# A change to a kernel

A Trainium2 kernel in Tile. Each change is traced through the code before it is run; then its result is given, and at the end why.

## The inputs

From the reference program:

~~~python
kernel_name = 'mk_conv_preact_d4_conv_nchw128_4a3cc7'
~~~

The reference program's inputs, by name, type and shape:

~~~text
x: float32 [8, 128, 64, 64]
L0_conv_conv_w: float32 [64, 64, 3, 3]
L0_conv_conv_b: float32 [64]
L0_conv_expand_w: float32 [64, 128]
L0_conv_concat_w: float32 [128, 64]
L0_conv_concat_b: float32 [64]
L0_conv_ln_g: float32 [64]
L0_conv_ln_b: float32 [64]
L0_conv_in_w: float32 [64, 256]
L0_conv_in_b: float32 [256]
L0_conv_conv1d_w: float32 [3, 128]
L0_conv_conv1d_b: float32 [128]
L0_conv_xproj_w: float32 [128, 36]
L0_conv_dt_w: float32 [4, 128]
L0_conv_dt_b: float32 [128]
L0_conv_A_log: float32 [128, 16]
L0_conv_D_ssm: float32 [128]
L0_conv_out_w: float32 [128, 64]
L0_conv_out_b: float32 [64]
L1_conv_w_down: float32 [128, 128, 9]
L1_conv_w_up: float32 [128, 128, 9]
L1_conv_w_right: float32 [128, 128, 9]
L1_conv_w_left: float32 [128, 128, 9]
L2_conv_w1: float32 [128, 128, 5, 1]
L2_conv_w3: float32 [128, 1, 3, 1]
L2_conv_w4: float32 [128, 3, 1, 8]
L3_conv_offset_w: float32 [27, 128, 3, 3]
L3_conv_offset_b: float32 [27]
L3_conv_dcn_w: float32 [128, 128, 3, 3]
L3_conv_dcn_b: float32 [128]
L3_conv_gamma: float32 [128]
L3_conv_beta: float32 [128]
~~~

## The kernel

This version passes the check below. Parts that the changes do not touch are left out, as marked.

~~~python
from contextlib import ExitStack
import numpy as np
import concourse.bass as bass
import concourse.tile as tile
from concourse import mybir
from concourse._compat import with_exitstack
from concourse.masks import make_identity
F32 = mybir.dt.float32
I32 = mybir.dt.int32
AF = mybir.ActivationFunctionType
ALU = mybir.AluOpType
PSUM = bass.MemoryType.PSUM
DRAM = bass.MemoryType.DRAM
P = 128
B, C, H, W = 8, 128, 64, 64
HW = H * W
NB2 = B // 2
GC, D, DI, N, R, KC = 64, 64, 128, 16, 4, 3
T = 512
TR = T // W
NCH = HW // T
KK = 9
SIDE = H + 3
SX = W + 4
NT = HW // P
@with_exitstack
def conv_preact_kernel(ctx: ExitStack, tc: tile.TileContext, a: dict, out: bass.AP):
# ... lines 28 to 30 left out
    const = ctx.enter_context(tc.tile_pool(name="const", bufs=1))
    dram = ctx.enter_context(tc.tile_pool(name="dram", bufs=1, space=DRAM))
    ident = const.tile([P, P], F32, name="ident")
    make_identity(nc, ident)
    gmat = const.tile([P, P], F32, name="gmat")
    nc.gpsimd.memset(gmat, 0.25)
    gview = gmat.rearrange("p (g q) -> p g q", q=4)
    nc.gpsimd.affine_select(
        out=gview, in_=gview, pattern=[[-4, 32], [0, 4]], compare_op=ALU.is_ge,
# ... lines 40 to 45 left out
    eps = const.tile([P, 1], F32, name="eps")
    nc.gpsimd.memset(eps, 1e-5)
    x1d = [dram.tile([C, HW], F32, name=f"x1d{b}") for b in range(B)]
    x2d = [dram.tile([C, HW], F32, name=f"x2d{b}") for b in range(B)]
    od = [dram.tile([C, HW], F32, name=f"od{b}") for b in range(B)]
    x3d = [dram.tile([C, HW], F32, name=f"x3d{b}") for b in range(B)]
    tables = [dram.tile([SIDE * SX, 2 * C], F32, name=f"table{b}") for b in range(B)]
    mid = [dram.tile([P // 2, T], F32, name=f"bcd{i}") for i in range(2)], [
        [[dram.tile([DI, T], F32, name=f"{n}d{i}{h}") for n in ("dt", "u")] for h in range(2)] for i in range(2)
    ]
    norm1 = const.tile([P, B, 2], F32, name="norm1")
    A, Z = range(NB2), range(NB2, B)
    norm2 = const.tile([P, B, 2], F32, name="norm2")
    st = const.tile([P, B * NCH, 6], F32, name="bn_st")
    xp = ctx.enter_context(tc.tile_pool(name="x", bufs=1))
    w1 = ctx.enter_context(tc.tile_pool(name="l1", bufs=2))
    X = xp.tile([P, HW, NB2], F32, name="X")
    layer0(tc, a, ident, gmat, x_in, x1d, mid, norm1, Layer1First(tc, a, w1, x1d, norm1, X))
    with tc.tile_pool(name="l2w", bufs=1) as wp, tc.tile_pool(name="l2", bufs=2) as w2, tc.tile_pool(
        name="l3", bufs=2
    ) as w3, tc.tile_pool(name="l12ps", bufs=1, space=PSUM) as p2, tc.tile_pool(
        name="l3ps", bufs=2, space=PSUM
    ) as p3, tc.tile_pool(name="l3pr", bufs=1, space=PSUM) as pr, tc.manual_schedule():
        bank = p2.tile([P, T], F32, name="ps_l1")
        ps_l1 = bank[:, 0 : W * NB2].rearrange("p (w b) -> p w b", b=NB2)
        add = lambda tiles, ahead, b: residual(
            tc, w1, tiles, ahead, bank, gmat, eps, x1d, x2d, X, [(i, b[i]) for i in range(NB2)], norm2
        )
        first = add(lambda: w3.tile([P, Layer3.G3 * 4 * C], F32, tag="got", name="x_got", bufs=6), 4, A)
        for _ in range(NCH):
            next(first)
        two = Layer2(tc, a, ident, gmat, eps, x2d, x3d, tables, norm2, wp, w2, p2)
        three = Layer3(tc, a, ident, tables, od, st, wp, w3, p3, pr, X.rearrange("p n b -> p (n b)"))
        N = two.TICKS
        plans = {}
        for b in range(B):
            for when, what in two.plan(b).items():
                plans.setdefault(b * N + when, []).extend(what)
        ahead = []
        def spread(thread, steps, first, last):
            ahead.append((thread, steps, first, last))
        spread(first, 3 * NCH, 0, 12)
        for i in range(NB2):
            spread(load_x(tc, w1, x1d, norm1, X, i, Z[i]), NCH + 1, 4 * i, 4 * i + 4)
        n_l1 = 4 * (H - 1)
        L1A, L1Z = 18, NB2 * N - 22
        early = N - L1A
        L1R = L1Z + 40
        spread(add(lambda: w1.tile([P, T], F32, name="x1", bufs=3), 1, Z), NB2 * NCH, L1Z, L1R)
        step = propagate(tc, a, w1, ps_l1, X)
        next(step)
        kept = {}
        spread(two.keep(three.KEEP, kept), three.KEEP * NCH, B * N + 8, B * N + 72)
        taken = {}
        for n in range(min(plans), (B + 1) * N):
            b, i = n // N - 1, n % N
            if n < N:
                l1 = n >= L1A
            else:
                l1 = [(min(m, L1Z) - N) * (n_l1 - early) // (L1Z - N) for m in (n, n + 1)]
                l1 = l1[1] - l1[0]
            if l1:
                next(step)
            if b >= 0:
                three.tick(b, i, two.done, 1, n >= L1R)
            if l1:
                next(step)
            for f in plans.pop(n, ()):
                f()
            for k, (thread, steps, first, last) in enumerate(ahead):
                while first <= n and taken.get(k, 0) < -(-steps * min(n + 1 - first, last - first) // (last - first)):
                    taken[k] = taken.get(k, 0) + 1
                    next(thread)
        while three.late:
            three.tick()
        finish(tc, a, eps, od, x3d, y_out, st, const, kept, three.kept, X.rearrange("p n b -> p (n b)"))
def layer0(tc, a, ident, gmat, x_in, x1d, mid, norm1, layer1):
    nc = tc.nc
    bcd, dtu = mid
    CH = 2 * T
    CR = CH // W
    NCK = HW // CH
    with ExitStack() as ctx:
        wp = ctx.enter_context(tc.tile_pool(name="l0w", bufs=1))
        w2 = ctx.enter_context(tc.tile_pool(name="l0", bufs=2))
        pu = ctx.enter_context(tc.tile_pool(name="l0u", bufs=1, space=PSUM))
        pb = ctx.enter_context(tc.tile_pool(name="l0b", bufs=2, space=PSUM))
        py = ctx.enter_context(tc.tile_pool(name="l0y", bufs=1, space=PSUM))
        pl = ctx.enter_context(tc.tile_pool(name="l01", bufs=1, space=PSUM))
        pg = ctx.enter_context(tc.tile_pool(name="l0g", bufs=2, space=PSUM))
        def load(name, shape, *parts):
            t = wp.tile(shape, F32, name=name)
            for sl, src in parts:
                nc.sync.dma_start(t[sl], src)
            return t
        ALL, LO, HI = slice(0, P), slice(0, 64), slice(64, P)
        both = lambda src: ((LO, src), (HI, src))
        expand_t = load("expand_t", [P, D], (ALL, a["expand_t"]))
        concat_w = load("concat_w", [P, D], (ALL, a["concat_w"]))
# ... lines 145 to 153 left out
        c1_rows = w2.tile([P, KC * DI], F32, tag="xz", name="c1_rows", bufs=1)
# ... lines 155 to 163 left out
        with tc.manual_schedule():
            nc.scalar.preload_act_table_set("exp_and_others")
            nc.vector.tensor_add(out_b, out_b, concat_b)
            eps = wp.tile([P, 1], F32, name="eps0")
            nc.gpsimd.memset(eps, 1e-5)
            def ps_g(name):
                return pg.tile([P, T], F32, tag="g", name=name)
            avg = wp.tile([P, P], F32, name="avg")
# ... lines 172 to 176 left out
            ec = wp.tile([D, D], F32, name="ec")
            nc.vector.tensor_copy(ec, ps[LO, 0:D])
            row = wp.tile([D, 1], F32, name="row")
            nc.vector.reduce_sum(row, ec, axis=mybir.AxisListType.X)
            nc.vector.tensor_scalar_mul(row, row, -1.0 / D)
            ecc = wp.tile([D, D], F32, name="ecc")
# ... lines 183 to 185 left out
            cbc = wp.tile([P, 1], F32, name="cbc")
# ... lines 187 to 194 left out
            w_k = wp.tile([P, KC, DI], F32, name="w_k")
# ... lines 196 to 198 left out
            b_xc = wp.tile([DI, KC], F32, name="b_xc")
            nc.vector.tensor_copy(b_xc[:, 0:1], c1_w[:, 2:3])
            for i in (1, 2):
                nc.vector.tensor_add(b_xc[:, i : i + 1], b_xc[:, i - 1 : i], c1_w[:, 2 - i : 3 - i])
            nc.vector.tensor_scalar(b_xc, b_xc, in_b[:, 0:1], c1_b, ALU.mult, ALU.add)
            ps = ps_g("ps_dt")
            nc.tensor.matmul(ps[:, 0:DI], lhsT=xdt_t, rhs=dt_w, start=True, stop=True)
            w_dt = wp.tile([DI, DI], F32, name="w_dt")
# ... lines 207 to 209 left out
            m_y = wp.tile([P, 4, 32], F32, name="m_y")
# ... lines 211 to 216 left out
            def norm_product(mv, gm, name):
                ps = ps_g("ps_gn")
                nc.tensor.matmul(ps[:, 0:1], lhsT=gmat, rhs=mv[:, 0:1], start=True, stop=True)
                nc.vector.tensor_copy(gm, ps[:, 0:1])
                dm = w2.tile([P, 3], F32, name=f"{name}_dm")
                nc.vector.tensor_sub(dm[:, 0:1], mv[:, 0:1], gm)
                nc.vector.scalar_tensor_tensor(
                    dm[:, 1:2], dm[:, 0:1], dm[:, 0:1], mv[:, 1:2], ALU.mult, ALU.add
                )
                ps = ps_g("ps_gv")
                nc.tensor.matmul(ps[:, 0:1], lhsT=gmat, rhs=dm[:, 1:2], start=True, stop=True)
                nc.vector.tensor_copy(dm[:, 2:3], ps[:, 0:1])
                return dm[:, 2:3]
            total = B * NCK
            norm0 = {}
            S = {}
            events = {}
            variances = []
            def logs(halves):
                for e, ln in halves:
                    nc.scalar.activation(ln, e, AF.Ln, bias=1.0)
                for v, _ in variances:
                    nc.scalar.activation(v, v, AF.Ln, bias=eps)
                nc.scalar.preload_act_table_set("exp_and_others")
                for v, rs in variances:
                    nc.scalar.activation(rs, v, AF.Exp, scale=-0.5)
                variances.clear()
            def at(when, what):
                events.setdefault(when, []).append(what)
            def plan_stats(b, t0):
                st = w2.tile([P, 8, 6], F32, name="st0")
                def part(i):
                    xs = w2.tile([P, T], F32, name="x_st", bufs=3)
                    nc.sync.dma_start(xs, x_in[b][:, i * T : (i + 1) * T])
                    at_next = lambda: nc.vector.bn_stats(st[:, i, :], xs)
                    return at_next
                def done():
                    mv = w2.tile([P, 2], F32, name="mv0")
                    nc.vector.bn_aggr(mv, st.rearrange("p a s -> p (a s)"))
                    gm = w2.tile([P, 1], F32, name="gm0")
                    rs = w2.tile([P, 1], F32, name="rs0")
                    variances.append((norm_product(mv, gm, "n0"), rs))
                    norm0[b] = gm, rs
                for i in range(8):
                    box = {}
                    at(t0 + 2 * i, lambda i=i, box=box: box.update(f=part(i)))
                    at(t0 + 2 * i + 3, lambda box=box: box["f"]())
                at(t0 + 20, done)
            def plan_chunk(c):
                b, g = c // NCK, c % NCK
                r0 = g * CR
                t0 = 16 * c
                s = S[c] = {}
                lo, hi = max(0, r0 - 1), min(H, r0 + CR + 1)
                first = lo - (r0 - 1)
                n_rows = hi - lo
                def load_x():
                    s["xr"] = w2.tile([P, CR + 2, W], F32, name="xr", bufs=1)
                    nc.sync.dma_start(
                        s["xr"][:, first : first + n_rows, :], x_in[b].rearrange("p (r w) -> p r w", w=W)[:, lo:hi, :]
                    )
                def normalize():
                    gm, rs = norm0[b]
                    s["xn"] = w2.tile([P, CR + 2, W], F32, name="xn", bufs=3)
                    sl = slice(first, first + n_rows)
                    nc.vector.tensor_scalar(s["xn"][:, sl, :], s["xr"][:, sl, :], gm, rs, ALU.subtract, ALU.mult)
                def half_x(h, rows=LO):
                    return s["xn"][rows, 1 + 8 * h : 9 + 8 * h, :].rearrange("p r w -> p (r w)")
                def t_product():
                    ps = ps_g("ps_t")
                    for h, sl in enumerate((LO, HI)):
                        nc.tensor.matmul(ps[sl, :], lhsT=ecc, rhs=half_x(h), start=True, stop=True)
                    s["tc"] = w2.tile([P, T], F32, name="tcen", bufs=1)
                    s["sq"] = w2.tile([P, T], F32, name="sq", bufs=1)
                    nc.scalar.activation(s["sq"], ps, AF.Square, bias=cbc)
                    nc.scalar.activation(s["tc"], ps, AF.Identity, bias=cbc)
                def t_var():
                    ps = ps_g("ps_var")
                    nc.tensor.matmul(ps, lhsT=avg, rhs=s["sq"], start=True, stop=True)
                    nc.scalar.copy(s["sq"], ps)
                    variances.append((s["sq"], s["sq"]))
                def t_norm():
                    q = s["q"] = w2.tile([P, KC - 1 + T], F32, name="q")
                    if g == 0:
                        nc.gpsimd.memset(q[LO, 0 : KC - 1], 0.0)
                    nc.gpsimd.tensor_mul(q[:, KC - 1 :], s["tc"], s["sq"])
                def t_edge():
                    q = s["q"]
                    if g:
                        nc.scalar.copy(q[LO, 0 : KC - 1], S[c - 1]["q"][HI, T:])
                    nc.scalar.copy(q[HI, 0 : KC - 1], q[LO, T:])
                def xs_product():
                    s["xz"] = w2.tile([DI, 6, T], F32, name="xz", bufs=1)
# ... lines 310 to 316 left out
                    for h, ps in enumerate(pss):
                        edge = KC - 1 if g == 0 and h == 0 else 0
                        x = s["xz"][:, h]
                        nc.scalar.activation(x[:, edge:], ps[:, edge:], AF.Identity, bias=b_xc[:, 2:3])
                        for i in range(edge):
                            nc.scalar.activation(
                                x[:, i : i + 1], ps[:, i : i + 1], AF.Identity, bias=b_xc[:, i : i + 1]
                            )
                def z_product():
                    pss = [ps_g("ps_z") for _ in range(2)]
                    for ps, sl in zip(pss, (LO, HI)):
                        nc.tensor.matmul(ps, lhsT=in_w[sl, DI:], rhs=s["q"][sl, KC - 1 :], start=True, stop=True)
                    for h, ps in enumerate(pss):
                        nc.scalar.activation(s["xz"][:, 2 + h], ps, AF.Identity, bias=in_b[:, 1:2])
                def silu():
                    act = w2.tile([DI, 4, T], F32, name="act")
                    nc.scalar.activation(act, s["xz"][:, 0:4], AF.Silu)
                    nc.scalar.preload_act_table_set("exp_and_others")
                    s["xc"], s["zs"] = act[:, 0:2], act[:, 2:4]
                def v_product(h):
                    if h == 0:
                        s["e"], s["rv"], s["w"] = (s["xz"][:, 2 * i : 2 * i + 2] for i in range(3))
                    ps = ps_g("ps_v")
                    nc.tensor.matmul(ps, lhsT=w_dt, rhs=s["xc"][:, h], start=True, stop=True)
                    nc.scalar.activation(s["e"][:, h], ps, AF.Abs, bias=dt_b)
                    nc.scalar.activation(s["rv"][:, h], ps, AF.Relu, bias=dt_b)
                def v_exp():
                    nc.scalar.activation(s["e"], s["e"], AF.Exp, scale=-1.0)
                def v_round():
                    nc.vector.tensor_scalar(s["w"], s["e"], 1.0, 1.0, ALU.add, ALU.subtract)
                def v_rest():
                    nc.gpsimd.tensor_sub(s["w"], s["e"], s["w"])
                def v_log():
                    logs([(s["e"], s["e"])])
                def v_sum(h):
                    w, dt = s["w"][:, h], s["rv"][:, h]
                    nc.gpsimd.tensor_add(w, w, s["e"][:, h])
                    nc.gpsimd.tensor_add(dt, w, dt)
                    nc.gpsimd.tensor_mul(w, dt, s["xc"][:, h])
                def v_store(h):
                    for k, t in enumerate((s["rv"], s["w"])):
                        nc.sync.dma_start(dtu[c % 2][h][k], t[:, h])
                def bc_product():
                    ps = ps_g("ps_bc")
                    for h in range(2):
                        nc.tensor.matmul(
                            ps[32 * h : 32 * h + 32], lhsT=xproj_w[:, R:], rhs=s["xc"][:, h], start=True, stop=True
                        )
                    bc = w2.tile([2 * 2 * N, T], F32, name="bc_n", bufs=1)
                    nc.scalar.copy(bc, ps[0 : 2 * 2 * N])
                    nc.sync.dma_start(bcd[c % 2], bc)
                def bc_spread(h):
                    b_in = s["b_in"] = w2.tile([P, T], F32, tag="tcen", name="b_in", bufs=1)
                    s["C", h] = w2.tile([P, T], F32, name="C")
                    for i, t in enumerate((b_in, s["C", h])):
                        at = 32 * h + N * i
                        nc.sync.dma_start(t, bcd[c % 2][at : at + N, :].unsqueeze(1).to_broadcast([N, 8, T]))
                def b_copy(h):
                    s["B", h] = pb.tile([P, T], F32, name="ps_b")
                    nc.scalar.copy(s["B", h], s["b_in"])
                def y_gate(h):
                    y = s["y", h] = w2.tile([DI, T], F32, name="y")
                    nc.vector.scalar_tensor_tensor(y, s["xc"][:, h], d_ssm, s["ps_y", h], ALU.mult, ALU.add)
                def y_mul(h):
                    y = s["y", h]
                    nc.gpsimd.tensor_mul(y, y, s["zs"][:, h])
                taps = [4] + [k for k in range(9) if k != 4]
                def conv_taps(ks):
                    if 4 in ks:
                        s["ps_c"] = ps_g("ps_c")
                        s["res"] = w2.tile([P, 2, T], F32, name="res", bufs=1)
# ... lines 388 to 399 left out
                    if taps[-1] in ks:
                        for h, sl in enumerate((HI, LO)):
                            nc.scalar.activation(
                                s["res"][HI, h], s["ps_c"][sl], AF.Relu, bias=conv_b[sl]
                            )
                def y_product():
                    ps = ps_g("ps_o")
                    for h, sl in enumerate((LO, HI)):
                        nc.tensor.matmul(ps[sl], lhsT=ec, rhs=half_x(h), start=True, stop=False)
                    for h, sl in enumerate((LO, HI)):
                        nc.tensor.matmul(ps[sl], lhsT=out_w, rhs=s["y", h], start=False, stop=True)
                    for h, sl in enumerate((LO, HI)):
                        nc.scalar.activation(s["res"][LO, h], ps[sl], AF.Relu, bias=out_b[sl])
                def out_load(h):
                    s["xo", h] = w2.tile([P, T], F32, tag="x_st", name="x_o", bufs=3)
                    at = g * CH + h * T
                    nc.sync.dma_start(s["xo", h], x_in[b][:, at : at + T])
                def out_add(h):
                    res = s["res"][:, h]
                    nc.gpsimd.tensor_add(res, res, s["xo", h])
                def out_store(h):
                    at = g * CH + h * T
                    nc.sync.dma_start(x1d[b][:, at : at + T], s["res"][:, h])
                def out_stats():
                    if g == 0:
                        s["st"] = w2.tile([P, 8, 6], F32, name="st1")
                    else:
                        s["st"] = S[c - 1]["st"]
                    for h in range(2):
                        nc.vector.bn_stats(s["st"][:, 2 * g + h, :], s["res"][:, h])
                def out_norm():
                    mv = w2.tile([P, 2], F32, name="mv1")
                    nc.vector.bn_aggr(mv, s["st"].rearrange("p a s -> p (a s)"))
                    variances.append((norm_product(mv, norm1[:, b, 0:1], "n1"), norm1[:, b, 1:2]))
                def also(f, *args):
                    return lambda: f(*args)
                at(t0 - 33, load_x)
                at(t0 - 27, normalize)
                at(t0 - 26, t_product)
# ... lines 439 to 458 left out
                at(t0 - 9, v_rest)
                at(t0 - 8, v_log)
                for i, ks in enumerate((taps[0:3], taps[3:5], taps[5:7], taps[7:9])):
                    at(t0 + 12 + i, also(conv_taps, ks))
                at(t0 + 20, y_product)
                for h in range(2):
                    at(t0 + 18 + h, also(out_load, h))
                    at(t0 + 21 + h, also(out_add, h))
                    at(t0 + 22 + h, also(out_store, h))
                at(t0 + 24, out_stats)
                if g == NCK - 1:
                    at(t0 + 28, out_norm)
            def where(i):
                return i // 16, i // 8 % 2, i // 2 % 4, 2 * (i % 2)
            steps = {}
            def spread(i, k, t):
                c, h, r, j0 = where(i)
                for j in (0, 1):
                    d = 32 * (j0 + j) + 8 * r
                    src = dtu[c % 2][h][k][d : d + 8, :]
                    nc.sync.dma_start(t[:, j], src.unsqueeze(0).to_broadcast([N, 8, T]))
            def step_dt(i):
                steps[i] = {"da": w2.tile([P, 2, T], F32, name="da", bufs=5)}
                spread(i, 0, steps[i]["da"])
            def step_u(i):
                steps[i]["hb"] = w2.tile([P, 2, T], F32, name="hb", bufs=6)
                spread(i, 1, steps[i]["hb"])
            def step_decay(i):
                _, _, r, j0 = where(i)
                da = steps[i]["da"]
                for j in (0, 1):
                    nc.scalar.activation(da[:, j], da[:, j], AF.Exp, scale=a_neg[:, r, j0 + j : j0 + j + 1])
            def step_scan(i):
                c, h, r, j0 = where(i)
                s, st = S[c], steps[i]
                if r == 0 and j0 == 0:
                    s["carry", h] = w2.tile([P, 4, 4], F32, name="carry")
                hb = st["hb"]
                ub = pu.tile([P, 2, T], F32, name="ps_ub")
                nc.vector.tensor_mul(ub, hb, s["B", h].unsqueeze(1).to_broadcast([P, 2, T]))
                for j in (0, 1):
                    if h:
                        start = s["carry", 0][:, r, j0 + j : j0 + j + 1]
                    elif c % NCK:
                        start = S[c - 1]["carry", 1][:, r, j0 + j : j0 + j + 1]
                    else:
                        start = 0.0
                    nc.vector.tensor_tensor_scan(
                        hb[:, j, :], st["da"][:, j, :], ub[:, j, :], start, ALU.mult, ALU.add
                    )
            def step_carry(i):
                c, h, r, j0 = where(i)
                nc.gpsimd.tensor_copy(S[c]["carry", h][:, r, j0 : j0 + 2], steps[i]["hb"][:, :, T - 1])
            def step_weigh(i):
                c, h, r, j0 = where(i)
                hb = steps[i]["hb"]
                nc.gpsimd.tensor_mul(hb, hb, S[c]["C", h].unsqueeze(1).to_broadcast([P, 2, T]))
            def round_sum(i):
                c, h, r, _ = where(i)
                if r == 0:
                    S[c]["ps_y", h] = py.tile([DI, T], F32, name="ps_y")
                for j in range(4):
                    nc.tensor.matmul(
                        S[c]["ps_y", h][32 * j : 32 * j + 32, :],
                        lhsT=m_y[:, r, :],
                        rhs=steps[i + j // 2]["hb"][:, j % 2, :],
                        start=(r == 0), stop=(r == 3),
                    )
            n_steps = 16 * total
            layer1.begin(16 * NCK, n_steps // 2 + 38, pl.tile([P, T], F32, name="ps_l1"))
            for c in range(total):
                plan_chunk(c)
                if c % NCK == 0:
                    plan_stats(c // NCK, 16 * c - 64)
            for i in range(min(events), n_steps + 60):
                if 0 <= i < n_steps:
                    step_scan(i)
                layer1.add(i)
                if 0 <= i + 4 < n_steps:
                    step_dt(i + 4)
                if i % 2 and 0 <= i - 3 < n_steps:
                    round_sum(i - 3)
                if 0 <= i + 3 < n_steps:
                    step_u(i + 3)
                if 0 <= i + 2 < n_steps:
                    step_decay(i + 2)
                if 0 <= i - 1 < n_steps:
                    step_carry(i - 1)
                    step_weigh(i - 1)
                for what in events.pop(i, ()):
                    what()
                layer1.products(i)
            layer1.rest()
            logs([])
def run(thread):
    for _ in thread:
        pass
class Layer1First:
    def __init__(self, tc, a, wp, x1d, norm1, X):
        self.tc, self.a, self.wp, self.x1d, self.norm1, self.X = tc, a, wp, x1d, norm1, X
    def begin(self, batch, first, bank):
        ps = bank[:, 0 : W * NB2].rearrange("p (w b) -> p w b", b=NB2)
        self.steps = propagate(self.tc, self.a, self.wp, ps, self.X)
        self.batch, self.first = batch, first
        self.loads, self.open = {}, False
        for i in range(NB2):
            self.loads[batch * (i + 1) + 26] = load_x(self.tc, self.wp, self.x1d, self.norm1, self.X, i, i)
        next(self.steps)
    def add(self, i):
        if self.open:
            next(self.steps)
            self.open = False
    def products(self, i):
        for first, thread in self.loads.items():
            if i >= first:
                next(thread, None)
        if i >= self.first:
            self.open = next(self.steps, None) is not None
    def rest(self):
        run(self.steps)
def load_x(tc, pool, x1d, norm1, X, i, b):
    nc = tc.nc
    gm, rs = norm1[:, b, 0:1], norm1[:, b, 1:2]
    shift = pool.tile([P, 1], F32, name="shift")
    nc.vector.scalar_tensor_tensor(shift, gm, -1.0, rs, ALU.mult, ALU.mult)
    x = None
    for s in range(0, HW + T, T):
        last, x = x, None
        if s < HW:
            x = pool.tile([P, T], F32, name="x1", bufs=3)
            nc.sync.dma_start(x, x1d[b][:, s : s + T])
        if last is not None:
            nc.scalar.activation(X[:, s - T : s, i], last, AF.Identity, bias=shift, scale=rs)
        yield 1
def propagate(tc, a, wp, ps, X):
    nc = tc.nc
    K, PAD = 9, 4
    for name in ("w_down", "w_up", "w_right", "w_left"):
        w = wp.tile([P, K, P], F32, tag="w_dir", name=name, bufs=1)
        nc.sync.dma_start(w, a[name])
        if name == "w_down":
            yield 0
        order = "p (h w) b -> p h w b" if name in ("w_down", "w_up") else "p (h w) b -> p w h b"
        v = X.rearrange(order, w=W)
        reverse = name in ("w_up", "w_left")
        for s in range(1, H):
            cur = H - 1 - s if reverse else s
            prev = cur + 1 if reverse else cur - 1
            for k in [PAD] + [k for k in range(K) if k != PAD]:
                c0, c1 = max(0, PAD - k), min(W, W + PAD - k)
                nc.tensor.matmul(
                    ps[:, c0:c1, :],
                    lhsT=w[:, k, :],
                    rhs=v[:, prev, c0 + k - PAD : c1 + k - PAD, :],
                    start=(k == PAD),
                    stop=(k == K - 1),
                )
            yield 1
            nc.vector.scalar_tensor_tensor(v[:, cur], ps, 0.0, v[:, cur], ALU.max, ALU.add)
            yield 2
def group_norm(tc, pool, ps, gmat, eps, st):
    nc = tc.nc
    mv = pool.tile([P, 2], F32, name="gn_mv")
    nc.vector.bn_aggr(mv, st.rearrange("p a s -> p (a s)"))
    yield
    nc.tensor.matmul(ps[:, 0:1], lhsT=gmat, rhs=mv[:, 0:1], start=True, stop=True)
    yield
    n = pool.tile([P, 4], F32, name="gn", bufs=4)
    gm, rs, shift, dm = (n[:, i : i + 1] for i in range(4))
    nc.vector.tensor_copy(gm, ps[:, 0:1])
    nc.vector.tensor_sub(dm, mv[:, 0:1], gm)
    nc.vector.scalar_tensor_tensor(rs, dm, dm, mv[:, 1:2], ALU.mult, ALU.add)
    yield
    nc.tensor.matmul(ps[:, 1:2], lhsT=gmat, rhs=rs, start=True, stop=True)
    yield
    nc.scalar.activation(rs, ps[:, 1:2], AF.Sqrt, bias=eps)
    yield
    nc.vector.reciprocal(rs, rs)
    nc.vector.scalar_tensor_tensor(shift, gm, -1.0, rs, ALU.mult, ALU.mult)
    yield rs, shift
def residual(tc, pool, tiles, ahead, ps, gmat, eps, x1d, x2d, X, parts, norm2):
    nc = tc.nc
    todo = [(i, b, g) for i, b in parts for g in range(NCH)]
    x = {}
    for n in range(-ahead, len(todo)):
        if n + ahead < len(todo):
            i, b, g = todo[n + ahead]
            x[n + ahead] = tiles()[:, 0:T]
            nc.sync.dma_start(x[n + ahead], x1d[b][:, g * T : (g + 1) * T])
        if n < 0:
            continue
        i, b, g = todo[n]
        s = slice(g * T, (g + 1) * T)
        if g == 0:
            st = pool.tile([P, NCH, 6], F32, name="st2")
        nc.vector.tensor_add(x[n], x[n], X[:, s, i])
        nc.sync.dma_start(x2d[b][:, s], x[n])
        nc.vector.bn_stats(st[:, g, :], x[n])
        if g == NCH - 1:
            *_, norm = group_norm(tc, pool, ps, gmat, eps, st)
            for k in range(2):
                nc.vector.tensor_copy(norm2[:, b, k : k + 1], norm[k])
        yield
class Layer2:
    TICKS = 96
    def __init__(self, tc, a, ident, gmat, eps, x2d, x3d, tables, norm2, wp, w2, pp):
        self.tc, self.ident, self.gmat, self.eps = tc, ident, gmat, eps
        self.x2d, self.x3d, self.tables, self.norm2 = x2d, x3d, tables, norm2
        self.w2, self.pp, self.wp = w2, pp, wp
        nc = self.nc = tc.nc
        self.w1 = wp.tile([P, 5, P], F32, name="w1")
        nc.sync.dma_start(self.w1, a["w1"])
        self.w3 = wp.tile([P, 3], F32, name="w3")
        nc.sync.dma_start(self.w3, a["w3"])
        self.w4s = wp.tile([P, 3, 8], F32, name="w4s")
        nc.sync.dma_start(self.w4s, a["w4"])
        self.offw = wp.tile([P, KK, 32], F32, name="offw")
        nc.vector.memset(self.offw, 0.0)
        nc.sync.dma_start(self.offw[:, :, 0 : 3 * KK], a["offset_w"])
        self.offb = wp.tile([P, 1], F32, name="offb")
# ... lines 679 to 682 left out
        self.w4 = wp.tile([P, 3, P], F32, name="w4")
# ... lines 684 to 688 left out
        base_i = w2.tile([P, NT, 3, 3, 2], I32, tag="fi", name="base_i", bufs=1)
# ... lines 690 to 699 left out
        self.base = wp.tile([P, NT, 2 * KK], F32, name="base")
        nc.vector.tensor_copy(self.base, base_i.rearrange("p t i j c -> p t (i j c)"))
    def plan(self, b):
        nc, w2, pp = self.nc, self.w2, self.pp
        events = {}
        def at(when, f, *args):
            events.setdefault(when, []).append(lambda: f(*args))
        rows = lambda ap: ap.rearrange("p (r w) -> p r w", w=W)
        x2_rows, x3_rows = rows(self.x2d[b]), rows(self.x3d[b])
        S = {}
        def clear():
            zero = w2.tile([SIDE, 4 * C], F32, tag="x3h", name="zero", bufs=1)
            nc.vector.memset(zero, 0.0)
            tab = self.tables[b].rearrange("(y x) c -> y x c", x=SX)
            for x0 in (0, 2 + W):
                nc.sync.dma_start(tab[:, x0 : x0 + 2, :], zero.rearrange("p (x c) -> p x c", x=2))
            for y, c0, c1 in ((0, 0, 2 * C), (1, 0, C), (2 + H, 0, 2 * C)):
                nc.sync.dma_start(tab[y, 2 : 2 + W, c0:c1], zero[0:W, c0:c1])
        def x2_load(g):
            lo, hi = max(0, g * TR - 1), min(H, g * TR + TR + 3)
            S["x2", g] = w2.tile([P, TR + 4, W], F32, name="x2")
            at_ = lo - (g * TR - 1)
            nc.sync.dma_start(S["x2", g][:, at_ : at_ + hi - lo, :], x2_rows[:, lo:hi, :])
            S["in", g] = lo, hi, at_
        def x2_norm(g):
            rs, shift = (self.norm2[:, b, i : i + 1] for i in range(2))
            lo, hi, at_ = S["in", g]
            S["xn", g] = w2.tile([P, TR + 4, W], F32, name="xn2")
            sl = slice(at_, at_ + hi - lo)
            nc.scalar.activation(S["xn", g][:, sl, :], S["x2", g][:, sl, :], AF.Identity, bias=shift, scale=rs)
        def t1_rows(g, top):
            return (0, 1) if top else (g * TR + 1, min(H, g * TR + TR + 1))
        def t1_product(g, top=False):
            a0, a1 = t1_rows(g, top)
            ps = S["ps_t1"] = pp.tile([P, TR, W], F32, tag="l2a", name="ps_t1")
            for k in (2, 0, 1, 3, 4):
# ... lines 736 to 739 left out
                nc.tensor.matmul(
                    ps[:, o0 - a0 : o1 - a0, :],
                    lhsT=self.w1[:, k, :],
                    rhs=S["xn", g][:, i0 + o0 : i0 + o1, :],
                    start=(k == 2),
                    stop=(k == 4),
                )
        def t1_copy(g, top=False):
            a0, a1 = t1_rows(g, top)
            if ("t1", g) not in S:
                t1 = S["t1", g] = w2.tile([P, TR + 2, W], F32, name="t1")
                if g == 0:
                    nc.vector.memset(t1[:, 0, :], 0.0)
                else:
                    nc.scalar.copy(t1[:, 0:2, :], S["t1", g - 1][:, TR : TR + 2, :])
                if g == NCH - 1:
                    nc.vector.memset(t1[:, TR + 1, :], 0.0)
            r = 1 - g * TR
            nc.scalar.copy(S["t1", g][:, a0 + r : a1 + r, :], S["ps_t1"][:, 0 : a1 - a0, :])
        def t4_product(g):
            ps = S["t4", g] = pp.tile([P, TR, W], F32, tag="l2b", name="ps_t4")
            for k in (1, 0, 2):
                dx = 2 * (k - 1)
                c0, c1 = max(0, -dx), min(W, W - dx)
                nc.tensor.matmul(
                    ps[:, :, c0:c1],
                    lhsT=self.w4[:, k, :],
                    rhs=S["xn", g][:, 1 : 1 + TR, c0 + dx : c1 + dx],
                    start=(k == 1),
                    stop=(k == 2),
                )
        def t3_start(g):
            acc = S["acc", g] = pp.tile([P, TR, W], F32, tag="l2a", name="ps_t3")
            nc.scalar.activation(acc, S["t1", g][:, 0:TR, :], AF.Identity, scale=self.w3[:, 0:1])
        def t3_gate(g):
            acc, t1, t4 = S["acc", g], S["t1", g], S["t4", g]
            nc.vector.scalar_tensor_tensor(acc, t1[:, 1 : 1 + TR, :], self.w3[:, 1:2], acc, ALU.mult, ALU.add)
            t3 = w2.tile([P, TR, W], F32, name="t3")
            nc.vector.scalar_tensor_tensor(t3, t1[:, 2 : 2 + TR, :], self.w3[:, 2:3], acc, ALU.mult, ALU.add)
            nc.vector.tensor_mul(t4, t3, t4)
            nc.vector.tensor_add(t3, S["x2", g][:, 1 : 1 + TR, :], t4)
            S["x3", g] = t3.rearrange("p r w -> p (r w)")
            nc.sync.dma_start(self.x3d[b][:, g * T : (g + 1) * T], S["x3", g])
        def x3_stats(g):
            if g == 0:
                S["st"] = w2.tile([P, NCH, 6], F32, name="st3")
            nc.vector.bn_stats(S["st"][:, g, :], S["x3", g])
        def x3_norm_stats(n):
            if n == 0:
                ps = pp.tile([P, T], F32, tag="l2a", name="gn_ps")
                S["norm"] = group_norm(self.tc, w2, ps, self.gmat, self.eps, S["st"])
            S["n3"] = next(S["norm"])
        HR = H // 2
        def x3_load(u):
            r0 = u * HR
            lo, hi = max(0, r0 - 1), min(H, r0 + HR + 1)
            S["x3h"] = w2.tile([P, HR + 2, W], F32, name="x3h", bufs=1)
            S["at"] = slice(lo - (r0 - 1), hi - (r0 - 1))
            if u:
                nc.vector.memset(S["x3h"][:, HR + 1, :], 0.0)
            nc.sync.dma_start(S["x3h"][:, S["at"], :], x3_rows[:, lo:hi, :])
        def x3_norm():
            rs, shift = S["n3"]
            v = S["x3h"][:, S["at"], :]
            nc.scalar.activation(v, v, AF.Identity, bias=shift, scale=rs)
        def tokens(t0):
            bank = "l2b" if t0 % 4 else "l2a"
            ps = S["tok", t0] = pp.tile([P, 2, 2, P], F32, tag=bank, name="ps_tok")
            for j in range(2):
                for dy in range(2):
                    r = 1 + 2 * ((t0 + j) % (NT // 2)) + dy
                    nc.tensor.transpose(
                        ps[:, j, dy, :], S["x3h"][:, r : r + 2, :].rearrange("p r w -> p (r w)"), self.ident
                    )
        def tokens_out(t0):
            if t0 % 4 == 0:
                S["tok"] = w2.tile([P, 4, 2, C], F32, name="tok")
            tok, j0 = S["tok"], t0 % 4
            nc.scalar.copy(tok[:, j0 : j0 + 2], S.pop(("tok", t0)))
            if j0 == 0:
                return
            tab = self.tables[b].rearrange("(y x) c -> x y c", x=SX)
            t0 -= j0
# ... lines 823 to 830 left out
        def offsets(ks, u):
            if 4 in ks:
                S["off"] = pp.tile([P, TR, W], F32, tag="l2b", name="ps_off")
# ... lines 834 to 847 left out
        def offsets_copy():
            omc = S["omc"] = w2.tile([P, T], F32, tag="t3", name="omc")
            nc.scalar.activation(omc, S["off"].rearrange("p r w -> p (r w)"), AF.Identity, bias=self.offb)
        def offsets_turn():
            ps = S["ps_om"] = pp.tile([P, 4, 4, 32], F32, tag="l2a", name="ps_om")
            for m in range(4):
                nc.tensor.transpose(
                    ps[:, m].rearrange("p j o -> p (j o)"), S["omc"][:, m * P : (m + 1) * P], self.ident
                )
        def offsets_out(u):
            ps = S["ps_om"]
            if u == 0:
                S["om"] = w2.tile([P, NT, 3 * KK], F32, name="om", bufs=1)
            om = S["om"][:, u * 16 : u * 16 + 16, :].rearrange("p (j m) o -> p m j o", m=4)
            for m in range(4):
                nc.scalar.copy(om[:, m], ps[:, m, :, 0 : 3 * KK])
        def yx(ap):
            v = ap.rearrange("p t (k c) -> p t k c", c=2)
            return v[:, :, :, 0], v[:, :, :, 1]
        def tile18(name, tag=None):
            return w2.tile([P, NT, 2 * KK], F32, tag=tag or name, name=name, bufs=1)
        def positions():
            pos = S["pos"] = tile18("pos")
            nc.vector.tensor_add(pos, S["om"][:, :, 0 : 2 * KK], self.base)
            nc.vector.tensor_scalar(pos, pos, -2.0, float(H), ALU.max, ALU.min)
            S["mask"] = w2.tile([P, NT, KK], F32, name="mask", bufs=1)
            nc.scalar.activation(S["mask"], S["om"][:, :, 2 * KK :], AF.Sigmoid)
        def floors():
            fi = w2.tile([P, NT, 2 * KK], I32, name="fi", bufs=1)
            nc.vector.tensor_copy(fi, S["pos"])
            fl = S["fl"] = tile18("fl")
            nc.vector.tensor_copy(fl, fi)
            up = S["up"] = tile18("up", "fi")
            nc.vector.tensor_tensor(up, fl, S["pos"], ALU.is_gt)
            nc.vector.tensor_sub(fl, fl, up)
        def fractions():
            nc.vector.tensor_sub(S["pos"], S["pos"], S["fl"])
            nc.vector.tensor_scalar(S["up"], S["pos"], -1.0, 1.0, ALU.mult, ALU.add)
            S["wgt"] = w2.tile([P, NT, KK, 4], F32, name="wgt")
            S["idx"] = w2.tile([P, NT, KK], I32, name="idx")
            fy, fx = yx(S["fl"])
            lin = S["lin"] = w2.tile([P, NT, KK], F32, name="lin", bufs=1)
            nc.vector.scalar_tensor_tensor(lin, fy, float(SX), fx, ALU.mult, ALU.add)
            nc.vector.tensor_scalar_add(S["idx"], lin, float(2 * SX + 2))
        def weights(dy):
            lo, hi = S["up"], S["pos"]
            nc.vector.tensor_mul(S["lin"], S["mask"], yx((lo, hi)[dy])[0])
            for dx, w in enumerate((lo, hi)):
                nc.vector.tensor_mul(S["wgt"][:, :, :, 2 * dx + dy], S["lin"], yx(w)[1])
            if dy:
                self.done[b] = S["idx"], S["wgt"]
        for g in range(NCH):
            t = 4 * g
            at(t - 4, x2_load, g)
# ... lines 902 to 932 left out
        at(82, weights, 1)
        return events
    def keep(self, batches, kept):
        room = [(tag, n) for tag, n in (("x2", 1), ("xn2", 1), ("t1", 1), ("t3", 1), ("tok", 2)) for _ in range(2)]
        todo = [(b, g) for b in range(B - batches, B) for g in range(NCH)]
        for tag, n in room + [("x3h", 4)]:
            t = self.w2.tile([P, n * T], F32, tag=tag, name="x3k", bufs=1 if tag == "x3h" else 2)
            for i in range(n):
                b, g = todo.pop(0)
                kept[b, g] = t[:, i * T : (i + 1) * T]
                self.nc.sync.dma_start(kept[b, g], self.x3d[b][:, g * T : (g + 1) * T])
                yield
class Layer3:
    PAIR, G3, WT = 2, 3, 4
    KEEP = 2
    def __init__(self, tc, a, ident, tables, od, st, wp, w2, pp, pr_pool, more):
        nc = self.nc = tc.nc
        self.ident, self.tables, self.od, self.st = ident, tables, od, st
        self.w2, self.pp, self.more = w2, pp, more
        self.dcn_w = wp.tile([P, KK, P], F32, name="dcn_w")
        nc.sync.dma_start(self.dcn_w, a["dcn_w"])
        self.dcn_b = wp.tile([P, 1], F32, name="dcn_b")
        nc.sync.dma_start(self.dcn_b, a["dcn_b"])
        self.prod = pr_pool.tile([P, 2, T], F32, name="prod")
        self.samp, self.blocks, self.kept = {}, {}, {}
        self.late = {}
        self.n = 0
    def later(self, ticks, f, *args):
        self.late.setdefault(self.n + ticks, []).append(lambda: f(*args))
    def block_weights(self, done, n):
        b, t = n // (NT // self.WT), n % (NT // self.WT) * self.WT
        if n in self.blocks or b not in done:
            return
        w = self.prod[:, n % 2, self.G3 * C : self.G3 * C + self.WT * KK * 2]
        w = self.blocks[n] = w.rearrange("p (t k q) -> p t k q", k=KK, q=2)
        self.nc.scalar.copy(w, done[b][1][:, t : t + self.WT, :, 0:2])
    def gather(self, b, t, k0, done, halves, more):
        nc, G3 = self.nc, self.G3
# ... lines 971 to 976 left out
        if not more:
            got = self.w2.tile([P, G3, 4, C], F32, name="got", bufs=6)
# ... lines 979 to 999 left out
        if t % self.PAIR == self.PAIR - 1:
            self.later(4, self.convolve, b, t + 1 - self.PAIR, k0)
    def sides(self, halves, got, prod):
        nc = self.nc
        if halves == 2:
            nc.vector.tensor_add(got[:, :, 0:2, :], prod, got[:, :, 2:4, :])
        else:
            nc.vector.tensor_add(prod[:, :, 0, :], prod[:, :, 0, :], got[:, :, 2, :])
            nc.vector.tensor_add(got[:, :, 1, :], prod[:, :, 1, :], got[:, :, 3, :])
            nc.vector.tensor_add(got[:, :, 0, :], prod[:, :, 0, :], got[:, :, 1, :])
    def turn(self, halves, got, t, k0):
        nc = self.nc
        ps = self.pp.tile([P, self.G3, P], F32, name="ps_s")
        for k in range(self.G3):
            if halves == 1:
                nc.tensor.transpose(ps[:, k, :], got[:, k, 0, :], self.ident)
                continue
            for q in range(2):
                nc.tensor.matmul(ps[:, k, :], lhsT=got[:, k, q, :], rhs=self.ident, start=(q == 0), stop=(q == 1))
        self.later(1, self.keep, ps, t, k0)
    def keep(self, ps, t, k0):
        if t % self.PAIR == 0:
            self.samp[k0] = self.w2.tile([P, self.G3, self.PAIR * P], F32, name="samp", bufs=4)
        col = t % self.PAIR * P
        self.nc.scalar.copy(self.samp[k0][:, :, col : col + P], ps)
    def convolve(self, b, t0, k0):
        nc, N2, samp = self.nc, self.PAIR * P, self.samp[k0]
        if k0 == 0:
            self.ps_o = self.pp.tile([P, N2], F32, name="ps_o", bufs=1)
        ps = self.ps_o
        for k in range(k0, k0 + self.G3):
            nc.tensor.matmul(
                ps, lhsT=self.dcn_w[:, k, :], rhs=samp[:, k - k0, :], start=(k == 0), stop=(k == KK - 1)
            )
        if k0 + self.G3 == KK:
            self.later(1, self.biased, b, t0, ps)
    def biased(self, b, t0, ps):
        nc, N2 = self.nc, self.PAIR * P
        n = (b - B + self.KEEP) * NCH + t0 // 4
        if t0 % 4 == 0 and n < 0:
            self.out = self.w2.tile([P, T], F32, name="o_out")
        elif t0 % 4 == 0:
            if n % 3 == 0:
                self.place = self.w2.tile([P, self.G3 * 4 * C], F32, tag="got", name="o_kept", bufs=6)
            self.out = self.kept[b, t0 // 4] = self.place[:, n % 3 * T : (n % 3 + 1) * T]
        o = self.out[:, t0 % 4 * P : t0 % 4 * P + N2]
        nc.scalar.activation(o, ps, AF.Identity, bias=self.dcn_b)
        if t0 % 4:
            self.later(2, self.store, b, t0 // 4, self.out)
    def store(self, b, g, out):
        if (b, g) not in self.kept:
            self.nc.sync.dma_start(self.od[b][:, g * T : (g + 1) * T], out)
        self.nc.vector.bn_stats(self.st[:, b * NCH + g, :], out)
    def tick(self, b=None, i=0, done=None, halves=2, more=False):
        for f in self.late.pop(self.n, ()):
            f()
        if b is not None:
            self.gather(b, i // 3, i % 3 * self.G3, done, halves, more)
        self.n += 1
def finish(tc, a, eps, od, x3d, y_out, st, wp, x3k, odk, room):
    nc = tc.nc
    E, AHEAD = 2 * T, 8
    gamma = wp.tile([P, 1], F32, name="gamma")
    nc.sync.dma_start(gamma, a["gamma"])
    beta = wp.tile([P, 1], F32, name="beta")
    nc.sync.dma_start(beta, a["beta"])
    todo = [(b, g) for b in range(B) if (b, 0) not in odk for g in range(HW // E)]
    def place(n):
        at = n % AHEAD * 2 * E
        return room[:, at : at + E], room[:, at + E : at + 2 * E]
    def loads(n):
        if n < len(todo):
            b, g = todo[n]
            for t, d in zip(place(n), (x3d, od)):
                nc.sync.dma_start(t, d[b][:, g * E : (g + 1) * E])
    for n in range(AHEAD):
        loads(n)
    mv = wp.tile([P, 2], F32, name="bn_mv")
    nc.vector.bn_aggr(mv, st.rearrange("p a s -> p (a s)"))
    sc = wp.tile([P, 1], F32, name="bn_sc")
# ... lines 1080 to 1082 left out
    shift = wp.tile([P, 1], F32, name="bn_shift")
# ... lines 1084 to 1086 left out
    parts = []
# ... lines 1088 to 1143 left out
def kernel(**inputs):
# ... lines 1145 to 1148 left out
    for name, v in layouts({k: np.asarray(v) for k, v in inputs.items()}).items():
        v = np.ascontiguousarray(v)
        arrays[f"in_{name}"] = v
        args[name] = nc.dram_tensor(f"in_{name}", v.shape, mybir.dt.from_np(v.dtype), kind="ExternalInput").ap()
    out = nc.dram_tensor("out", (B, C, H, W), F32, kind="ExternalOutput").ap()
# ... lines 1154 to 1157 left out
~~~

## The check

Each version is built for the chip and then run in the instruction-level simulator with its race detector on. The run must end, and the outputs must be finite and agree with the reference within bounds. A version can fail by a data race, a semaphore race, a deadlock, NaN or inf, wrong values, a read of memory that it has not written, or a refusal by the build. The simulator fills memory that was never written with NaN and refuses most reads of bytes that still belong to an earlier tile. Tile gives a tile its slot at its first write; tiles of one tag take their slots in the order in which the code first writes them, while other ready work may be reordered; a deadlock over slots is found when the kernel is built.

## Change 1, to the kernel above

~~~diff
--- before.py
+++ after.py
@@ -68,10 +68,12 @@
     ) as p3, tc.tile_pool(name="l3pr", bufs=1, space=PSUM) as pr, tc.manual_schedule():
         bank = p2.tile([P, T], F32, name="ps_l1")
         ps_l1 = bank[:, 0 : W * NB2].rearrange("p (w b) -> p w b", b=NB2)
+        def parts(b):
+            return [(0, b[0], g) for g in range(NCH)] + [(i, b[i], g) for g in range(NCH) for i in range(1, NB2)]
         add = lambda tiles, ahead, b: residual(
-            tc, w1, tiles, ahead, bank, gmat, eps, x1d, x2d, X, [(i, b[i]) for i in range(NB2)], norm2
+            tc, w1, tiles, ahead, bank[:, 2 * P :], gmat, eps, x1d, x2d, X, b, norm2
         )
-        first = add(lambda: w3.tile([P, Layer3.G3 * 4 * C], F32, tag="got", name="x_got", bufs=6), 4, A)
+        first = add(lambda: w3.tile([P, Layer3.G3 * 4 * C], F32, tag="got", name="x_got", bufs=6), 4, parts(A))
         for _ in range(NCH):
             next(first)
         two = Layer2(tc, a, ident, gmat, eps, x2d, x3d, tables, norm2, wp, w2, p2)
@@ -84,14 +86,14 @@
         ahead = []
         def spread(thread, steps, first, last):
             ahead.append((thread, steps, first, last))
-        spread(first, 3 * NCH, 0, 12)
-        for i in range(NB2):
-            spread(load_x(tc, w1, x1d, norm1, X, i, Z[i]), NCH + 1, 4 * i, 4 * i + 4)
+        spread(first, 3 * NCH, 0, NCH)
+        loads = [(i, Z[i], g) for g in range(NCH) for i in range(NB2)]
+        spread(load_x(tc, w1, x1d, norm1, X, loads), NCH * NB2 + 1, 1, NCH + 1)
         n_l1 = 4 * (H - 1)
-        L1A, L1Z = 18, NB2 * N - 22
-        early = N - L1A
+        L1A, L1Z = 4, NB2 * N - 22
+        early = N - L1A + NCH
         L1R = L1Z + 40
-        spread(add(lambda: w1.tile([P, T], F32, name="x1", bufs=3), 1, Z), NB2 * NCH, L1Z, L1R)
+        spread(add(lambda: w1.tile([P, T], F32, name="x1", bufs=3), 1, [(i, Z[i], g) for i in range(NB2) for g in range(NCH)]), NB2 * NCH, L1Z, L1R)
         step = propagate(tc, a, w1, ps_l1, X)
         next(step)
         kept = {}
@@ -100,7 +102,7 @@
         for n in range(min(plans), (B + 1) * N):
             b, i = n // N - 1, n % N
             if n < N:
-                l1 = n >= L1A
+                l1 = (n >= L1A) + (L1A <= n < L1A + NCH)
             else:
                 l1 = [(min(m, L1Z) - N) * (n_l1 - early) // (L1Z - N) for m in (n, n + 1)]
                 l1 = l1[1] - l1[0]
@@ -110,8 +112,12 @@
                 three.tick(b, i, two.done, 1, n >= L1R)
             if l1:
                 next(step)
+            if l1 > 1:
+                next(step)
             for f in plans.pop(n, ()):
                 f()
+            if l1 > 1:
+                next(step)
             for k, (thread, steps, first, last) in enumerate(ahead):
                 while first <= n and taken.get(k, 0) < -(-steps * min(n + 1 - first, last - first) // (last - first)):
                     taken[k] = taken.get(k, 0) + 1
@@ -465,9 +471,9 @@
                     at(t0 + 18 + h, also(out_load, h))
                     at(t0 + 21 + h, also(out_add, h))
                     at(t0 + 22 + h, also(out_store, h))
-                at(t0 + 24, out_stats)
+                at(t0 + 23, out_stats)
                 if g == NCK - 1:
-                    at(t0 + 28, out_norm)
+                    at(t0 + 24, out_norm)
             def where(i):
                 return i // 16, i // 8 % 2, i // 2 % 4, 2 * (i % 2)
             steps = {}
@@ -525,7 +531,7 @@
                         start=(r == 0), stop=(r == 3),
                     )
             n_steps = 16 * total
-            layer1.begin(16 * NCK, n_steps // 2 + 38, pl.tile([P, T], F32, name="ps_l1"))
+            layer1.begin(16 * NCK, n_steps // 2 + 13, pl.tile([P, T], F32, name="ps_l1"))
             for c in range(total):
                 plan_chunk(c)
                 if c % NCK == 0:
@@ -562,7 +568,9 @@
         self.batch, self.first = batch, first
         self.loads, self.open = {}, False
         for i in range(NB2):
-            self.loads[batch * (i + 1) + 26] = load_x(self.tc, self.wp, self.x1d, self.norm1, self.X, i, i)
+            self.loads[batch * (i + 1) + 10] = load_x(
+                self.tc, self.wp, self.x1d, self.norm1, self.X, [(i, i, g) for g in range(NCH)]
+            )
         next(self.steps)
     def add(self, i):
         if self.open:
@@ -576,19 +584,26 @@
             self.open = next(self.steps, None) is not None
     def rest(self):
         run(self.steps)
-def load_x(tc, pool, x1d, norm1, X, i, b):
+def load_x(tc, pool, x1d, norm1, X, parts):
     nc = tc.nc
-    gm, rs = norm1[:, b, 0:1], norm1[:, b, 1:2]
-    shift = pool.tile([P, 1], F32, name="shift")
-    nc.vector.scalar_tensor_tensor(shift, gm, -1.0, rs, ALU.mult, ALU.mult)
-    x = None
-    for s in range(0, HW + T, T):
-        last, x = x, None
-        if s < HW:
+    shifts = {}
+    for _, b, _ in parts:
+        if b not in shifts:
+            shifts[b] = pool.tile([P, 1], F32, name="shift", bufs=NB2 + 1)
+            gm, rs = norm1[:, b, 0:1], norm1[:, b, 1:2]
+            nc.vector.scalar_tensor_tensor(shifts[b], gm, -1.0, rs, ALU.mult, ALU.mult)
+    last = None
+    for part in [*parts, None]:
+        if part:
+            _, b, g = part
             x = pool.tile([P, T], F32, name="x1", bufs=3)
-            nc.sync.dma_start(x, x1d[b][:, s : s + T])
-        if last is not None:
-            nc.scalar.activation(X[:, s - T : s, i], last, AF.Identity, bias=shift, scale=rs)
+            nc.sync.dma_start(x, x1d[b][:, g * T : (g + 1) * T])
+        if last:
+            (i, b, g), t = last
+            nc.scalar.activation(
+                X[:, g * T : (g + 1) * T, i], t, AF.Identity, bias=shifts[b], scale=norm1[:, b, 1:2]
+            )
+        last = (part, x) if part else None
         yield 1
 def propagate(tc, a, wp, ps, X):
     nc = tc.nc
@@ -638,8 +653,8 @@
     yield rs, shift
 def residual(tc, pool, tiles, ahead, ps, gmat, eps, x1d, x2d, X, parts, norm2):
     nc = tc.nc
-    todo = [(i, b, g) for i, b in parts for g in range(NCH)]
-    x = {}
+    todo = parts
+    x, sts = {}, {}
     for n in range(-ahead, len(todo)):
         if n + ahead < len(todo):
             i, b, g = todo[n + ahead]
@@ -650,7 +665,8 @@
         i, b, g = todo[n]
         s = slice(g * T, (g + 1) * T)
         if g == 0:
-            st = pool.tile([P, NCH, 6], F32, name="st2")
+            sts[b] = pool.tile([P, NCH, 6], F32, name="st2", bufs=4)
+        st = sts[b]
         nc.vector.tensor_add(x[n], x[n], X[:, s, i])
         nc.sync.dma_start(x2d[b][:, s], x[n])
         nc.vector.bn_stats(st[:, g, :], x[n])
~~~

### Trace

1. Hunks in order.
- a. `parts(b)` orders the residual chunks: batch 0 whole, then batches 1 to 3 interleaved by g. `group_norm` gets `bank[:, 2 * P :]`, columns 256 onward of PSUM tile `ps_l1`.
- b. `first` is spread over ticks 0 to 8. One `load_x` thread for Z, 33 steps over ticks 1 to 9. `L1A` = 4, `early` = 100. The Z residual keeps its order.
- c. `l1` is 2 for n = 4 to 11, with two extra `next(step)`.
- d. `out_stats` moves to t0+23, `out_norm` to t0+24.
- e. The first `propagate` of layer 0 starts at 256+13 = 269.
- f. `load_x` for batch i starts at 64(i+1)+10.
- g. `load_x` takes parts; tag `shift` gets bufs 5.
- h. `st2` is per batch, bufs 4.

2. Hunk d. Is `res` complete at t0+23? `out_add` runs at t0+21 and t0+22, so both halves are traced before `out_stats`. `out_norm` at t0+24 follows the last `bn_stats`. Closed.

3. Hunks d and f: who writes `norm1[:, b, 1:2]` before `load_x` reads it? `out_norm` writes gm at once and appends the variance to `variances`; rs is written in `logs`, called by `v_log` at `t0 - 8` of each chunk.
- Batch b: last chunk c = 4b+3, t0 = 64b+48, `out_norm` at 64b+72 = 64(b+1)+8.
- `v_log` times are 16c-8; chunk c = 4b+5 gives 64b+72, the same tick.
- `events[64b+72]` is filled in plan order: chunk 4b+3 is planned before chunk 4b+5, so `out_norm` runs first and `v_log` flushes it.
- Batch 0: tick 72, `load_x` at 74. Batch 3: tick 264, `load_x` at 266. Batch 7: tick 520, no chunk 33; the closing `logs([])` writes it before the Z loads.
The old numbers agree with this reading: t0+28 = 76, next `v_log` 88, load 90.
The `x1d` stores end at t0+23 = 64b+71, before the first load.

4. Hunk e. Batch 3's thread starts at 266: step k (from 0) runs at tick 266+k and writes X chunk k-1. Chunk 0 is written at 267, chunk g at 267+g. `products(269)` issues row s=1, reading row 0; `add(270)` writes row 1. Row s is touched at 268+s and 269+s. Row 8 lies in chunk 1 (written at 268), row 56 in chunk 7 (written at 274, touched at 324). `w_down` taps shift only columns within row `prev`, so no unwritten row is read. The loop runs to tick 571; 252 rows end at tick 520, and later `next(self.steps, None)` returns None, leaving `open` False.

5. Hunks a and b: is each X chunk of A read by the residual before Z overwrites it? `first` takes ceil(24(n+1)/8) = 3(n+1) steps by tick n, so tick n handles g = n for i = 1, 2, 3. Batch 0 was consumed by the 8 early `next(first)`. The load thread takes ceil(33·min(n,8)/8) steps by tick n: 5, 9, 13, …, 33. Step k writes part k-2 (k from 1), so tick 1 writes parts 0 to 3 (g=0), tick n writes g = n-1, tick 8 writes g=7. The residual read g at tick g, one tick earlier. The generator has 33 yields, and 33 are taken; `first` has 32, and 8+24 are taken.

6. Hunk c: does the second `propagate` stay behind the loads? Ticks 4 to 11 do two rows each: tick n does rows 2(n-4)+1 and 2(n-4)+2. Tick 4 does rows 1, 2 (chunk 0, written tick 1). Tick 7 does rows 7, 8; row 8 is chunk 1, written tick 2. Tick 11 does rows 15, 16; all chunks are in by tick 8. The calls pair up as matmuls, add, matmuls, add.
Count for n < 96: 92 + 8 = 100 = `early`. The rest: 152 rows over 362-96 = 266 ticks, at most 1 per tick, total 252. The last row falls at n=361; the Z residual starts at tick 362 and sees finished X. The generator yields 1 + 504 times, all matched.

7. Hunk a: PSUM sharing of `bank`. `ps_l1` is columns 0 to 255; `group_norm` now uses columns 256 and 257. At tick 7, g=7 for i = 1 to 3 runs `group_norm` three times while propagation is live. Can its `start=True` break an open group? The Trainium skill, PSUM — Partial Sum Buffer, states that a first matmul clears the written-bits of the whole bank, not the data. The spread loop runs at the end of the tick, after the last add, so no group is open in program order: `*_, norm = group_norm(...)` runs to completion within one step. The row group's first matmul, k=4, covers c0=0 to c1=64, all 256 columns, with start; the other eight accumulate.
With the columns now disjoint, could the scheduler place a norm matmul inside a row group? The code sits under `tc.manual_schedule()`. Tile serializes two engines on one bank within a tensor, so the norm matmul waits on the preceding vector add and the next row's matmuls wait on the vector and scalar reads of columns 256, 257. The last such read is the Sqrt of `ps[:, 1:2]`, which follows both norm matmuls. So the chain add, norm matmul, copy, norm matmul, Sqrt, next row holds. The same page warns that same-bank access by two engines collides even on disjoint columns; the bank tracking covers that. A small doubt stays here.

8. Slots.
- `st2` bufs 4: batch 0 is released after `bn_aggr`; batches 1 to 3 are live together, three slots. Z runs one batch at a time.
- `gn` bufs 4: three norms at tick 7, each released after its copies into `norm2`; layer 2's come from pool `w2`.
- `shift` bufs 5: four live for Z, the A ones read out in layer 0. Every call now passes bufs 5.
- `x1` bufs 3: at most two live per step. In layer 0 the threads run 9 ticks, 64 apart, without overlap.
- `got` bufs 6: ahead 4 plus the current one makes five; gathers start at tick 96.
Growth is a few hundred bytes per partition in pool `l1` (`st2` 192 bytes × 2 more, `shift` 3 more); the SBUF total cannot be formed.

9. Readers of `x2d` and `norm2`. Batch 0 is done before `Layer2` is built, as before. Batches 1 to 3 finish at tick 7; their `x2_load` starts at 96b-4. Z is unchanged. The schedule lines 902 to 932 and `gather` are left out; `gather` uses X only as `more` from `L1R`, which does not move.

10. Earlier stats and norm in layer 0: `ps_g` tag g, bufs 2. `conv_taps` holds `ps_c` from t0+12 to t0+15, evacuated there. `norm_product` at t0+24 allocates two tiles and evacuates each at once. `st1` bufs 2: one per batch. `mv1` and `n1_dm` bufs 2: released in the same tick by the flush. Lines 439 to 458 are left out, so other g tiles held across tick t0+24 cannot be checked; the printed users evacuate within their own call.

11. Operands: the activation with pointer bias and scale into strided X is the old form; a PSUM slice at column 256 is 4-byte aligned and inside one bank.

12. No fault is found. The riskiest new accesses are `norm1[:, b, 1:2]` read at 64(b+1)+10, closed by `v_log` following `out_norm` in the same tick, and the norm matmuls in the live `ps_l1` bank, closed by their place after the add at the tick's end. The version should pass; an out-of-space refusal or reordering in that bank is the residual risk.

Verdict before the run: it passes the check (chance of passing: 80 in 100).

### Result

The version passed the check. It also gave the right result on a Trainium2 chip.

## Why change 1 passed

A near version deadlocked:

~~~text
DeadlockException: Deadlock detected!
Tile shift_15870 (needed by I-15871, InstTensorScalarPtr from kernel.py::589) is waiting for a slot of tag 'shift' (without tag= or offset=, a tile's tag is its name) of pool 'l1' (bufs=2); all of that tag's slots are held by shift_15862, shift_15866.
If the tiles on a line above must be live at the same time, raise bufs= for their tag or give some of them another tag.
  line 1161, in kernel: with tile.TileContext(nc) as tc:
~~~

From that version to this one:

~~~diff
--- before.py
+++ after.py
@@ -88,6 +88,6 @@
             ahead.append((thread, steps, first, last))
         spread(first, 3 * NCH, 0, NCH)
-        for i in range(NB2):
-            spread(load_x(tc, w1, x1d, norm1, X, i, Z[i]), NCH + 1, 1, NCH + 2)
+        loads = [(i, Z[i], g) for g in range(NCH) for i in range(NB2)]
+        spread(load_x(tc, w1, x1d, norm1, X, loads), NCH * NB2 + 1, 1, NCH + 1)
         n_l1 = 4 * (H - 1)
         L1A, L1Z = 4, NB2 * N - 22
@@ -569,5 +569,7 @@
         self.loads, self.open = {}, False
         for i in range(NB2):
-            self.loads[batch * (i + 1) + 10] = load_x(self.tc, self.wp, self.x1d, self.norm1, self.X, i, i)
+            self.loads[batch * (i + 1) + 10] = load_x(
+                self.tc, self.wp, self.x1d, self.norm1, self.X, [(i, i, g) for g in range(NCH)]
+            )
         next(self.steps)
     def add(self, i):
@@ -583,17 +585,24 @@
     def rest(self):
         run(self.steps)
-def load_x(tc, pool, x1d, norm1, X, i, b):
+def load_x(tc, pool, x1d, norm1, X, parts):
     nc = tc.nc
-    gm, rs = norm1[:, b, 0:1], norm1[:, b, 1:2]
-    shift = pool.tile([P, 1], F32, name="shift")
-    nc.vector.scalar_tensor_tensor(shift, gm, -1.0, rs, ALU.mult, ALU.mult)
-    x = None
-    for s in range(0, HW + T, T):
-        last, x = x, None
-        if s < HW:
+    shifts = {}
+    for _, b, _ in parts:
+        if b not in shifts:
+            shifts[b] = pool.tile([P, 1], F32, name="shift", bufs=NB2 + 1)
+            gm, rs = norm1[:, b, 0:1], norm1[:, b, 1:2]
+            nc.vector.scalar_tensor_tensor(shifts[b], gm, -1.0, rs, ALU.mult, ALU.mult)
+    last = None
+    for part in [*parts, None]:
+        if part:
+            _, b, g = part
             x = pool.tile([P, T], F32, name="x1", bufs=3)
-            nc.sync.dma_start(x, x1d[b][:, s : s + T])
-        if last is not None:
-            nc.scalar.activation(X[:, s - T : s, i], last, AF.Identity, bias=shift, scale=rs)
+            nc.sync.dma_start(x, x1d[b][:, g * T : (g + 1) * T])
+        if last:
+            (i, b, g), t = last
+            nc.scalar.activation(
+                X[:, g * T : (g + 1) * T, i], t, AF.Identity, bias=shifts[b], scale=norm1[:, b, 1:2]
+            )
+        last = (part, x) if part else None
         yield 1
 def propagate(tc, a, wp, ps, X):
~~~

The weakest place is tag `shift` in pool `l1`, once the four Z batches load into `X` interleaved by chunk. All four shifts are then live until the last chunk. The message gives the rule: tiles live together need as many slots as their number. `pool.tile([P, 1], F32, name="shift", bufs=NB2 + 1)` gives five slots for four tiles.

The near version ran four `load_x` threads over the same ticks with `pool.tile([P, 1], F32, name="shift")`, which takes the pool's bufs=2. The third `scalar_tensor_tensor`, I-15871, needed `shift_15870` while `shift_15862` and `shift_15866` held both slots.

The message does not print the cycle. The first two threads never reach their last activation and never release their shifts. The build finds this, so no program reaches a chip.

The original kernel held the same two-slot line safely, because `4 * i, 4 * i + 4` finished each thread before the next began. The single thread over `loads` also holds only two `x1` tiles per step. No run that raises only `shift` is shown.

The trace in hindsight. Step 8 decided it: "`shift` bufs 5: four live for Z", with two `x1` tiles live.

False details, all harmless:
- Step 4, "touched at 324": those matmuls read row 55; row 56 is first touched by the add at 325.
- Step 4, "252 rows end at tick 520": the last add is at 521.
- Step 10, "released in the same tick by the flush": batch 7's `n1_dm` stays until the closing `logs([])`, and `mv1` is last read in `norm_product`.
- Step 10, "the printed users evacuate within their own call": `conv_taps` holds `ps_c` across four calls, t0+12 to t0+15. No chunk holds it at the tick of `out_norm`, which is the next chunk's t0+8.
- Step 1b, "ticks 0 to 8" and "ticks 1 to 9": the end tick is excluded, so `first` runs in ticks 0 to 7 and the loads in ticks 1 to 8, as step 5 counts.

Step 9 (`gather` and X) and step 10 (other g tiles) rested on left-out lines; step 7 assumed the behaviour of `manual_schedule`. The pass settles the space and bank-order doubts for this build, and the chip run gave the right result.

To carry over. When a change makes staggered generator threads overlap in a Tile kernel, count for each tag they allocate, small per-batch tiles such as `shift` included, how many tiles are live together, and compare that with the tag's bufs.
